# A change to a kernel

A Trainium2 kernel in raw Bass. Each change is traced through the code before it is run; then its result is given, and at the end why.

## The inputs

From the reference program:

~~~python
kernel_name = 'mk_perceiver_d1_seqx_r2_f9c0ec'
~~~

The reference program's inputs, by name, type and shape:

~~~text
x: float32 [2, 128, 512]
ctx_1024: float32 [2, 2048, 512]
mask_BxS2_bf0: bool [2, 2048]
L0_xattn_wq: float32 [512, 512]
L0_xattn_bq: float32 [512]
L0_xattn_wk: float32 [512, 512]
L0_xattn_bk: float32 [512]
L0_xattn_wv: float32 [512, 512]
L0_xattn_bv: float32 [512]
L0_xattn_wo: float32 [512, 512]
L0_xattn_bo: float32 [512]
L0_attn_Wq: float32 [512, 512]
L0_attn_bq: float32 [512]
L0_attn_Wk: float32 [512, 512]
L0_attn_bk: float32 [512]
L0_attn_Wv: float32 [512, 512]
L0_attn_bv: float32 [512]
L0_attn_Wo: float32 [512, 512]
L0_attn_bo: float32 [512]
L0_ffn_gate_w: float32 [8, 512]
L0_ffn_w1: float32 [8, 512, 512]
L0_ffn_b1: float32 [8, 512]
L0_ffn_w2: float32 [8, 512, 512]
L0_ffn_b2: float32 [8, 512]
L0_ffn_w3: float32 [8, 512, 512]
L0_ffn_b3: float32 [8, 512]
L0_ffn_sw1: float32 [512, 512]
L0_ffn_sb1: float32 [512]
L0_ffn_sw2: float32 [512, 512]
L0_ffn_sb2: float32 [512]
L0_ffn_sw3: float32 [512, 512]
L0_ffn_sb3: float32 [512]
~~~

## The kernel

This version passes the check below. Parts that the changes do not touch are left out, as marked.

~~~python
from contextlib import ExitStack
import concourse.bass as bass
from concourse import mybir
F32 = mybir.dt.float32
F32R = mybir.dt.float32r
U8 = mybir.dt.uint8
ALU = mybir.AluOpType
ACT = mybir.ActivationFunctionType
AX = mybir.AxisListType
P = 128
BANK = 512
B, T, D = 2, 128, 512
TOK = B * T
S2 = 2048
H, HD = 16, 32
IC = D // P
HPC = P // HD
SC = float(HD) ** -0.5
EPS = 1e-5
NEG = -1.0e30
STAGES = 2 * B
HS = H // 2
OC = HS // HPC
HW = OC * P
CK = 256
NCH = S2 // CK
KT = S2 // P
PAIRS = HS // 2
STEPS = KT // 2
STAGE_STEPS = PAIRS * STEPS
UNITS = 2 * HS
SCORES_AT = {0: 2, 1: 3, 3: 4, **{2 * (u - 3): u for u in range(5, UNITS)}}
EXP_AT = {1: 2, 2: 3, **{2 * (u - 3) + 2: u for u in range(4, UNITS)}}
SPLIT_W_AT = {5: 0, 9: 1}
SPLIT_C_AT = {13: 0, 17: 1}
FAC_AT = max(EXP_AT) + 1
LAG = 3
TB = 3
PTS = 3
PB = 4
KROWS = 3 * HD + 1
E = 8
NE = E + 1
GATE_STEPS = 3 + 6 * B
FC = 4
def perceiver_kernel(nc, x, ctxT, mask, xwT, xbias, awT, abias, rowbias, gateT,
                     w1, w3, w2, eb, eb2, out):
    q_dram = nc.dram_tensor("q_stack", [3 * HD, IC, HPC, TOK], F32, kind="Internal").ap()
    mask_dram = nc.dram_tensor("mask_row", [B, S2], F32, kind="Internal").ap()
    ctx = ExitStack()
    with ctx:
        def sb(name, shape, dt=F32, scope=ctx):
            return scope.enter_context(nc.sbuf_tensor(name, shape, dt))
        def sem(name):
            return ctx.enter_context(nc.semaphore(name))
        ident = sb("ident", [P, P])
        bias_x = sb("bias_x", [P, 3, IC])
        bias_a = sb("bias_a", [P, 3, IC])
        aT = sb("aT", [P, IC, TOK])
        stat = sb("stat", [P, B, 6])
        mv = sb("mv", [P, B, 2])
        std = sb("std", [P, B])
        rstd = sb("rstd", [P, B])
        epsc = sb("epsc", [P, 1])
        proj = ExitStack()
        wraw = sb("wraw", [P, 2, IC, HW], F32, proj)
        w_hi = sb("w_hi", [P, 2, IC, HW], F32R, proj)
        w_lo = sb("w_lo", [P, 2, IC, HW], F32R, proj)
# ... lines 69 to 71 left out
        x1 = sb("x1", [P, B, D])
        rb_x = sb("rb_x", [P, D])
        rb_a = sb("rb_a", [P, D])
        att = ExitStack()
        craw = sb("craw", [P, 2, IC, CK], F32, att)
        c_hi = sb("c_hi", [P, 2, IC, CK], F32R, att)
        c_lo = sb("c_lo", [P, 2, IC, CK], F32R, att)
        qst = sb("qst", [P, OC, HPC, T], F32R, att)
        kst = sb("kst", [P, OC, HPC, S2], F32R, att)
        v_hi = sb("v_hi", [P, KT, HW], F32R, att)
        v_lo = sb("v_lo", [P, KT, HW], F32R, att)
        pt_hi = sb("pt_hi", [P, PB, BANK], F32R, att)
        pt_lo = sb("pt_lo", [P, PB, BANK], F32R, att)
        nmx = sb("nmx", [P, OC, 2, HPC], F32, att)
        den = sb("den", [P, OC, 2, HPC], F32, att)
        fac = sb("fac", [P, OC, 2, HPC], F32, att)
        nmin = sb("nmin", [P, OC, HPC], F32, att)
        dsum = sb("dsum", [P, OC, HPC], F32, att)
        oraw = sb("oraw", [P, OC, 2, T], F32, att)
        prob = sb("prob", [P, 4, S2], F32, att)
        k_parts = [prob[:, 2 + n, :].rearrange("p (l o k) -> p l o k", l=2, o=OC) for n in range(2)]
        fac_rep = prob[:, 0, 0:UNITS * HD].rearrange("p (u d) -> p u d", u=UNITS)
        x_a = prob[:, 0, 0:B * D].rearrange("p (b d) -> p b d", b=B)
        xn_a = prob[:, 0, B * D:2 * B * D].rearrange("p (b d) -> p b d", b=B)
        xnT_a = prob[:, 1, 0:IC * TOK].rearrange("p (c t) -> p c t", c=IC)
        wq_a = prob[:, 2, 0:IC * D].rearrange("p (c d) -> p c d", c=IC)
        mask_u = aT[0:B, :, :].rearrange("p c t -> p (c t)").bitcast(U8)[:, 0:S2]
        mask_r = v_lo[0:B, 0:S2 // HW, :].rearrange("p k d -> p (k d)")
        mask_nan = sb("mask_nan", [B, 2], F32, att)
        q_hi = kst[:, 0, 0, 0:IC * TOK].rearrange("p (c t) -> p c t", c=IC)
        q_lo = kst[:, 0, 1, 0:IC * TOK].rearrange("p (c t) -> p c t", c=IC)
# ... lines 103 to 146 left out
        S = ctx.enter_context(nc.psum_tensor("S", [P, 4, BANK], F32))
        TP = ctx.enter_context(nc.psum_tensor("TP", [P, TB, BANK], F32))
        O = ctx.enter_context(nc.psum_tensor("O", [P, BANK], F32))
        mask_in, x_in, wq_in, bias_in = sem("mask_in"), sem("x_in"), sem("wq_in"), sem("bias_in")
        consts = sem("consts")
        ones_made = sem("ones_made")
        mask_made, mask_stored = sem("mask_made"), sem("mask_stored")
# ... lines 154 to 158 left out
        w_hi_made, w_made = sem("w_hi_made"), sem("w_made")
# ... lines 160 to 162 left out
        v_mm, v_hi_out, v_out = sem("v_mm"), sem("v_hi_out"), sem("v_out")
        q_stacked = sem("q_stacked")
        s_mm, nmx_made, exp_done = sem("s_mm"), sem("nmx_made"), sem("exp_done")
        t_mm, pt_hi_out, pt_out, pv_mm, o_out = sem("t_mm"), sem("pt_hi_out"), sem("pt_out"), sem("pv_mm"), sem("o_out")
        fac_step, fac_exp, fac_made, rb_mm = sem("fac_step"), sem("fac_exp"), sem("fac_made"), sem("rb_mm")
        o_normed, a_done = sem("o_normed"), sem("a_done")
        late_w = [sem(f"late_w{i}") for i in range(5)]
        x1_in, row_in, rb_v_in, ffn_small_in = sem("x1_in"), sem("row_in"), sem("rb_v_in"), sem("ffn_small_in")
        bo_added, oproj_mm, x1_done = sem("bo_added"), sem("oproj_mm"), sem("x1_done")
# ... lines 172 to 177 left out
        gate_mm, gate_step, gate_exp, combT_mm, combT_out, b2_mm, acc_step = (
            sem(n) for n in ("gate_mm", "gate_step", "gate_exp", "combT_mm", "combT_out", "b2_mm", "acc_step"))
        eraw_in = [sem(f"eraw_in_{n}") for n in ("w1", "w3", "w2")]
        e_hi_made, e_made = sem("e_hi_made"), sem("e_made")
        h_mm, silu_made, g_made, g_hi_made, g_split, y_mm = (
            sem(n) for n in ("h_mm", "silu_made", "g_made", "g_hi_made", "g_split", "y_mm"))
        out_stored = sem("out_stored")
        KST = 3 * 16
        QST = 2 * 16
        QSTORED = 3 * HPC * 16
        PROJ = [x for c in range(NCH - 2) for x in (("K", c), ("V", c))] + [
            ("K", NCH - 2), ("K", NCH - 1), ("V", NCH - 2), ("V", NCH - 1)]
        PROJ.insert(PROJ.index(("V", NCH // 2 + 1)) + 1, ("S", 0))
        PROJ.insert(PROJ.index(("K", NCH - 1)) + 1, ("S", 1))
        def unit(u):
            return 2 * (u // 4) + u % 2, u % 4 // 2
        def f32(ap):
            return ap.bitcast(F32)
        def all_stages(eng, first, stage):
            first()
            stage(0, False)
            with eng.Fori(1, STAGES - 1) as s:
                stage(s, False)
            stage(STAGES - 1, True)
        def all_experts(eng, expert):
            expert(0, 0, True, False)
            expert(1, 1, False, False)
            with eng.Fori(1, NE // 2) as k:
                expert(2 * k, 0, False, False)
                expert(2 * k + 1, 1, False, False)
            expert(NE - 1, 0, False, True)
        def e_hi(slot):
            return (e_hi0, e_hi1)[slot]
        def e_lo(slot):
            return (e_lo0, e_lo1)[slot]
# ... lines 213 to 221 left out
        def _(sp):
            def first():
                sp.dma_start(x_a, x.rearrange("b t d -> t b d")).then_inc(x_in, 16)
                sp.dma_start(wq_a, xwT[0]).then_inc(wq_in, 16)
                sp.dma_start(bias_x[:, :, :], xbias).then_inc(bias_in, 16)
                sp.dma_start(bias_a[:, :, :], abias).then_inc(bias_in, 16)
                sp.dma_start(mask_u, mask).then_inc(mask_in, 16)
                sp.wait_ge(mask_made, 5)
                sp.dma_start(mask_dram, f32(mask_r)).then_inc(mask_stored, 16)
                sp.wait_ge(q_lo_out, 2)
                for g in range(HPC):
                    for n, part in enumerate((q_hi, q_hi, q_lo)):
                        sp.dma_start(q_dram[n * HD:(n + 1) * HD, :, g, :],
                                     f32(part[g * HD:(g + 1) * HD])).then_inc(q_stored, 16)
                sp.wait_ge(mask_stored, 16)
                sp.wait_ge(q_stored, QSTORED)
            def stage(s, last):
                b, half = s // 2, s % 2
                for c in range(NCH):
                    if c == 0:
                        sp.wait_ge(s_mm, UNITS * s)
                        sp.dma_start(f32(qst[0:3 * HD, :, :, :]).rearrange("p o g t -> p (o g) t"),
                                     q_dram[:, bass.ds(half * OC, OC), :, bass.ds(b * T, T)].rearrange(
                                         "p o g t -> p (o g) t")).then_inc(q_stacked, 16)
                        sp.dma_start(f32(kst[3 * HD:KROWS, :, :, :]).rearrange("p o g k -> p (o g) k"),
                                     mask_dram[bass.ds(b, 1), :].unsqueeze(1).to_broadcast([1, HS, S2])
                                     ).then_inc(q_stacked, 16)
                    if c % 2:
                        sp.wait_ge(k_hi_out, s * NCH + c + 1)
                        for g in range(HPC):
                            rows = slice(g * HD, (g + 1) * HD)
                            for at, part in ((0, 0), (2 * HD, 0), (HD, 1)):
                                if g == 0 and part == 1:
                                    sp.wait_ge(k_out, s * NCH + c + 1)
                                sp.dma_start(f32(kst[at:at + HD, :, g, (c - 1) * CK:(c + 1) * CK]),
                                             k_parts[c // 2 % 2][rows, part]).then_inc(k_stacked[g][c // 2 % 2], 16)
# ... lines 258 to 268 left out
            def ffn_small():
                sp.dma_start(gw[:, :, :], gateT).then_inc(ffn_small_in, 16)
                sp.dma_start(ebs[:, :, :, :], eb).then_inc(ffn_small_in, 16)
                sp.dma_start(b2s[:, :], eb2).then_inc(ffn_small_in, 16)
            def expert(e, slot, first_one, last_one):
                for k, w in enumerate((w1, w3, w2)):
                    if not first_one:
                        sp.wait_ge(e_made, 3 * e + k - 2)
                    sp.dma_start(eraw[:, k], w[e] if isinstance(e, int) else w[bass.ds(e, 1)].rearrange(
                        "e p c d -> (e p) c d")).then_inc(eraw_in[k], 16)
                if first_one:
                    ffn_small()
            all_experts(sp, expert)
            sp.wait_ge(acc_step, B * (NE + 1))
            sp.dma_start(out.rearrange("b t d -> t b d"), x1[:, :, :]).then_inc(out_stored, 16)
            sp.wait_ge(out_stored, 16)
        @block.gpsimd
        def _(pool):
            def first():
                constants()
            def stage(s, last):
                if last:
                    return
                for n in range(2):
                    pool.wait_ge(w_hi_made, 2 * s + 3 + n)
                    nc.gpsimd.tensor_tensor(w_lo[:, n], wraw[:, n], f32(w_hi[:, n]), ALU.subtract).then_inc(w_made, 1)
                for c in range(2):
                    pool.wait_ge(c_hi_made, (s + 1) * NCH + c + 1)
                    nc.gpsimd.tensor_tensor(c_lo[:, c], craw[:, c], f32(c_hi[:, c]), ALU.subtract).then_inc(c01_made, 1)
            def constants():
                nc.gpsimd.memset(ident[:, :], 0.0).then_inc(consts, 1)
                nc.gpsimd.memset(epsc[:, :], EPS).then_inc(consts, 1)
                pool.wait_ge(consts, 2)
                nc.gpsimd.affine_select(out=ident[:, :], in_=ident[:, :], compare_op=ALU.not_equal, fill=1.0,
                                        base=0, pattern=[[-1, P]], channel_multiplier=1).then_inc(consts, 1)
            all_stages(pool, first, stage)
            pool.wait_ge(a_done, STAGES * OC)
            nc.gpsimd.memset(causal[:, :], 0.0).then_inc(consts, 1)
            pool.wait_ge(consts, 4)
            nc.gpsimd.affine_select(out=causal[:, :], in_=causal[:, :], compare_op=ALU.is_ge, fill=NEG,
                                    base=0, pattern=[[-1, T]], channel_multiplier=1).then_inc(consts, 1)
            for n in range(B * HPC):
                pool.wait_ge(ss_rd, n + 1)
                nc.gpsimd.tensor_tensor(sc_s[:, n], sc_s[:, n], srd[:, n, :].unsqueeze(2).to_broadcast([P, IC, T]),
                                        ALU.mult).then_inc(ss_normed, 1)
        @block.tensor
        def _(pe):
            def products(out_ap, a, b):
                for ic in range(IC):
                    (ah, al), (bh, bl) = a(ic), b(ic)
                    for n, (l, r) in enumerate(((ah, bh), (ah, bl), (al, bh))):
                        mm = nc.tensor.matmul(out_ap, l, r, start=(ic == 0 and n == 0),
                                              stop=(ic == IC - 1 and n == 2))
                return mm
            def plain(out_ap, a, b):
                for ic in range(IC):
                    mm = nc.tensor.matmul(out_ap, a(ic), b(ic), start=(ic == 0), stop=(ic == IC - 1))
                return mm
            def transpose_x(n, src):
                for b in range(B):
                    pe.wait_ge(ln_done, B * n + b + 1)
# ... lines 330 to 333 left out
            def first():
                pe.wait_ge(consts, 3)
                pe.wait_ge(ones_made, 1)
                transpose_x(0, xn_a)
                pe.wait_ge(wq_in, 16)
                pe.wait_ge(xT_out, B)
                for oc in range(IC):
                    mm = plain(S[:, oc // 2, (oc % 2) * TOK:(oc % 2 + 1) * TOK],
                               lambda ic: wq_a[:, ic, oc * P:(oc + 1) * P], lambda ic: xnT_a[:, ic, :])
                    if oc % 2:
                        mm.then_inc(q_mm, 1)
# ... lines 345 to 368 left out
            def scores(s, u):
                h, half = unit(u)
                if u == 0:
                    pe.wait_ge(q_stacked, QST * (s + 1))
                    pe.wait_ge(o_normed, s)
                half_in, all_in = KST * (NCH // 4 * s + 1), KST * (NCH // 4) * (s + 1)
                for g, n, count in {0: [(0, 0, half_in), (0, 1, half_in)], 1: [(1, 0, half_in), (1, 1, half_in)],
                                    2: [(0, 0, all_in), (0, 1, all_in)], 3: [(1, 0, all_in), (1, 1, all_in)],
                                    4: [(2, 0, all_in), (3, 0, all_in), (2, 1, half_in)],
                                    5: [(2, 1, all_in), (3, 1, all_in)]}.get(u, []):
                    pe.wait_ge(k_stacked[g][n], count)
                if u >= 2:
                    pe.wait_ge(exp_done, UNITS * s + u - 1)
                for n in range(2):
                    keys = slice((2 * half + n) * BANK, (2 * half + n + 1) * BANK)
                    mm = nc.tensor.matmul(S[:, 2 * (u % 2) + n, :], qst[0:KROWS, h // HPC, h % HPC, :],
                                          kst[0:KROWS, h // HPC, h % HPC, keys], start=True, stop=True)
                mm.then_inc(s_mm, 1)
            def transposes(s, g):
                p, j = g // STEPS, g % STEPS
                if j % (STEPS // 2) == 0:
                    pe.wait_ge(exp_done, UNITS * s + 4 * p + 4 * j // STEPS + 2)
                if g >= TB:
                    pe.wait_ge(pt_out, s * STAGE_STEPS + g - TB + 1)
                elif g == 0:
                    pe.wait_ge(k_out, (s + 1) * NCH)
                elif g == 2:
                    pe.wait_ge(v_out, s * NCH + NCH - 1)
                for k in range(2):
                    for hl in range(2):
                        kt = 2 * j + k
                        mm = nc.tensor.transpose(TP[:, g % TB, (2 * k + hl) * P:(2 * k + hl + 1) * P],
                                                 prob[:, (2 * p + hl) % 4, kt * P:(kt + 1) * P], ident[:, :])
                mm.then_inc(t_mm, 1)
            def times_v(s, g):
                p, j = g // STEPS, g % STEPS
                pe.wait_ge(pt_out, s * STAGE_STEPS + g + 1)
                if g == 0:
                    pe.wait_ge(v_out, (s + 1) * NCH)
                elif j == 0:
                    pe.wait_ge(o_out, s * PAIRS + p)
                cols, half = slice((p // 2) * P, (p // 2 + 1) * P), j // (STEPS // 2)
                for k in range(2):
                    kt, pc = 2 * j + k, slice(k * 2 * P, (k + 1) * 2 * P)
                    for n, (l, r) in enumerate(((v_hi, pt_hi), (v_hi, pt_lo), (v_lo, pt_hi))):
                        mm = nc.tensor.matmul(O[:, half * 2 * P:(half + 1) * 2 * P], l[:, kt, cols], r[:, g % PB, pc],
                                              start=(kt % (KT // 2) == 0 and n == 0),
                                              stop=(kt % (KT // 2) == KT // 2 - 1 and n == 2))
                mm.then_inc(pv_mm, 1)
            def stage(s, last):
                for what, n in PROJ:
                    {"K": project_k, "V": project_v, "S": scores}[what](s, n)
                for g in range(STAGE_STEPS + LAG):
                    if g < STAGE_STEPS:
                        if g % STEPS == LAG - 1 and g >= LAG:
                            times_v(s, g - LAG)
                        if g in SCORES_AT and g >= 2:
                            scores(s, SCORES_AT[g])
                        transposes(s, g)
                        if g < 2:
                            scores(s, SCORES_AT[g])
                    if g == STAGE_STEPS:
                        pe.wait_ge(fac_made, s + 1)
                        for n in range(2 * OC):
                            mm = nc.tensor.matmul(S[:, 0, n * P:(n + 1) * P],
                                                  fac_rep[:, n * HPC:(n + 1) * HPC, :].rearrange("p h d -> p (h d)"),
                                                  ident[:, :], start=True, stop=True)
                        mm.then_inc(rb_mm, 1)
                    if g >= LAG and (g >= STAGE_STEPS or g % STEPS != LAG - 1):
                        times_v(s, g - LAG)
            all_stages(pe, first, stage)
            for b in range(B):
                if b == 0:
                    pe.wait_ge(late_w[0], 16)
                    pe.wait_ge(a_done, STAGES // B * OC)
                else:
                    pe.wait_ge(a_done, STAGES * OC)
                plain(S[:, 1 + b, :], lambda ic: aT[:, ic, b * T:(b + 1) * T], lambda ic: wo_x[:, ic, :]).then_inc(oproj_mm, 1)
            transpose_x(1, xn)
            pe.wait_ge(xT_out, 2 * B)
# ... lines 449 to 545 left out
                                  lambda ic: (x3_hi[:, ic, :], x3_lo[:, ic, :]))
                mm.then_inc(h_mm, 1)
            def down(e, slot):
                pe.wait_ge(g_split, FC * e + FC)
                pe.wait_ge(e_made, 3 * e + 3)
                pe.wait_ge(acc_step, B * e)
                for b in range(B):
                    mm = products(S[:, 2 * slot + b, :],
                                  lambda ic: (g_hi[:, slot, ic, b * T:(b + 1) * T], g_lo[:, slot, ic, b * T:(b + 1) * T]),
                                  lambda ic: (e_hi(slot)[:, 2, ic, :], e_lo(slot)[:, 2, ic, :]))
                    mm.then_inc(y_mm, 1)
            def expert(e, slot, first_one, last_one):
                for f in range(FC):
                    if f == 2 and isinstance(e, int) and e == 1:
                        second_biases()
                    if f == 2 and not first_one:
                        down(e - 1, 1 - slot)
                    up(e, slot, f)
                    if f == 0 and first_one:
                        gate()
                    if f == 2 and first_one:
                        weights_transposed()
                if last_one:
                    down(e, slot)
            all_experts(pe, expert)
        @block.scalar
        def _(act):
# ... lines 573 to 584 left out
            def split_c(s, c):
                act.wait_ge(craw_in[c % 2], 16 * (s * (NCH // 2) + c // 2 + 1))
                nc.scalar.copy(c_hi[:, c % 2], craw[:, c % 2]).then_inc(c_hi_made, 1)
            def first():
                load_w(0)
                load_c(0, 0)
                load_c(0, 1)
                act.wait_ge(consts, 2)
                for b in range(B):
                    ln_sqrt(0, b)
                split_w(0, 0)
                split_w(0, 1)
                split_c(0, 0)
                split_c(0, 1)
                for n in range(2):
                    act.wait_ge(q_made, n + 1)
                    nc.scalar.copy(q_hi[:, 2 * n:2 * n + 2, :], q_raw[:, 2 * n:2 * n + 2, :]).then_inc(q_hi_out, 1)
            def exps(s, u):
                h, half = unit(u)
                act.wait_ge(nmx_made, s * UNITS + u + 1)
                if u == 0:
                    act.wait_ge(t_mm, s * STAGE_STEPS)
                elif u >= 8:
                    act.wait_ge(t_mm, s * STAGE_STEPS + (u // 4 - 1) * STEPS)
                at = slice(half * 2 * BANK, (half + 1) * 2 * BANK)
                one = (slice(None), h // HPC, half, slice(h % HPC, h % HPC + 1))
                nc.scalar.activation(prob[:, h % 4, at], S[:, 2 * (u % 2):2 * (u % 2) + 2, :].rearrange("p n k -> p (n k)"),
                                     ACT.Exp, bias=nmx[one], accum_out=den[one]).then_inc(exp_done, 1)
            def stage(s, last):
                for what, n in PROJ:
                    if what == "K":
                        if n + 2 < NCH or not last:
                            wait_chunk(act, s, n)
                            load_c(s + (n + 2) // NCH, (n + 2) % NCH)
                        if n == 1 and not last:
                            load_w(s + 1)
                    elif what == "V":
                        act.wait_ge(v_mm, s * NCH + n + 1)
                        src = TP[:, 2, :] if n % 2 == 0 else O[:, :]
                        nc.scalar.copy(v_hi[:, 2 * n:2 * n + 2, :].rearrange("p k d -> p (k d)"), src).then_inc(v_hi_out, 1)
                        if n + 2 < NCH:
                            split_c(s, n + 2)
                    elif what == "S":
                        exps(s, n)
                for g in range(STAGE_STEPS):
                    p, j = g // STEPS, g % STEPS
                    act.wait_ge(t_mm, s * STAGE_STEPS + g + 1)
                    if g >= PB:
                        act.wait_ge(pv_mm, s * STAGE_STEPS + g - PB + 1)
                    nc.scalar.copy(pt_hi[:, g % PB, :], TP[:, g % TB, :]).then_inc(pt_hi_out, 1)
                    if g in EXP_AT:
                        exps(s, EXP_AT[g])
                    if g == FAC_AT + 1:
                        act.wait_ge(fac_step, 5 * s + 2)
                        nc.scalar.activation(fac[:, :, :, :], fac[:, :, :, :], ACT.Exp).then_inc(fac_exp, 1)
                    if not last:
                        if g in SPLIT_W_AT:
                            split_w(s + 1, SPLIT_W_AT[g])
                        if g in SPLIT_C_AT:
                            split_c(s + 1, SPLIT_C_AT[g])
# ... lines 645 to 686 left out
            def expert(e, slot, first_one, last_one):
                for f in range(FC):
                    if f < 3 and not last_one and not (first_one and f < 2):
                        split_e(e + 1, 1 - slot, f)
                    act.wait_ge(h_mm, FC * e + f + 1)
                    act.wait_ge(ffn_small_in, 48)
                    nc.scalar.activation(silu[:, f % 2, :], up_bank(f)[:, 0:TOK], ACT.Silu,
                                         bias=ebs[:, 0, bass.ds(e, 1), f]).then_inc(silu_made, 1)
                    act.wait_ge(g_made, FC * e + f + 1)
                    if f == 0 and (not isinstance(e, int) or e >= 2):
                        act.wait_ge(y_mm, B * (e - 1))
                    nc.scalar.copy(g_hi[:, slot, f, :], gf[:, f % 2, :]).then_inc(g_hi_made, 1)
            all_experts(act, expert)
        @block.vector
        def _(dve):
# ... lines 702 to 717 left out
            def split_c(s, c):
                dve.wait_ge(c_hi_made, s * NCH + c + 1)
                nc.vector.tensor_tensor(c_lo[:, c % 2], craw[:, c % 2], f32(c_hi[:, c % 2]), ALU.subtract).then_inc(c01_made if c < 2 else c_made, 1)
            def first():
                nc.vector.memset(f32(qst[3 * HD:KROWS, :, :, :]), 1.0).then_inc(ones_made, 1)
                dve.wait_ge(x_in, 16)
                for b in range(B):
                    layer_norm(0, b, x_a, xn_a)
                for b in range(B):
                    transposed_out(0, b, xnT_a)
                split_w(0, 0)
                split_w(0, 1)
                split_c(0, 0)
                split_c(0, 1)
                dve.wait_ge(mask_in, 16)
                nc.vector.tensor_reduce(mask_nan[:, 0:1], mask_u, AX.X, ALU.min).then_inc(mask_made, 1)
                dve.wait_ge(mask_made, 1)
                nc.vector.tensor_scalar(mask_nan[:, 0:1], mask_nan[:, 0:1], -3.0e38, 10.0, ALU.mult, ALU.mult).then_inc(mask_made, 1)
                dve.wait_ge(mask_made, 2)
                nc.vector.tensor_tensor(mask_nan[:, 1:2], mask_nan[:, 0:1], mask_nan[:, 0:1], ALU.subtract).then_inc(mask_made, 1)
                dve.wait_ge(mask_made, 3)
                nc.vector.tensor_scalar(mask_r, mask_u, NEG, mask_nan[:, 1:2], ALU.mult, ALU.add).then_inc(mask_made, 2)
                dve.wait_ge(bias_in, 32)
                for n in range(2):
                    dve.wait_ge(q_mm, n + 1)
                    for o in range(2):
                        oc = 2 * n + o
                        i = nc.vector.tensor_scalar(q_raw[:, oc, :], S[:, n, o * TOK:(o + 1) * TOK],
                                                    bias_x[:, 0, oc:oc + 1], SC, ALU.add, ALU.mult)
                    i.then_inc(q_made, 1)
                for n in range(2):
                    dve.wait_ge(q_hi_out, n + 1)
                    nc.vector.tensor_tensor(q_lo[:, 2 * n:2 * n + 2, :], q_raw[:, 2 * n:2 * n + 2, :],
                                            f32(q_hi[:, 2 * n:2 * n + 2, :]), ALU.subtract).then_inc(q_lo_out, 1)
                dve.wait_ge(mask_stored, 16)
            def maximum(s, u):
                h, half = unit(u)
                if u == 0:
                    dve.wait_ge(exp_done, UNITS * s)
                dve.wait_ge(s_mm, s * UNITS + u + 1)
                nc.vector.tensor_reduce(nmx[:, h // HPC, half, h % HPC:h % HPC + 1],
                                        S[:, 2 * (u % 2):2 * (u % 2) + 2, :].rearrange("p n k -> p (n k)"),
                                        AX.X, ALU.max, negate=True).then_inc(nmx_made, 1)
            def outputs_out(s, p):
                dve.wait_ge(pv_mm, s * STAGE_STEPS + (p + 1) * STEPS)
                if p == 0:
                    dve.wait_ge(o_normed, s)
                for hl in range(2):
                    g = (2 * p + hl) % HPC
                    i = nc.vector.tensor_copy(oraw[g * HD:(g + 1) * HD, p // 2, :, :],
                                              O[g * HD:(g + 1) * HD, :].rearrange("p (i l t) -> p i l t", i=2, l=2)[:, :, hl, :])
                i.then_inc(o_out, 1)
            def factors_start(s):
                dve.wait_ge(exp_done, UNITS * (s + 1))
                nc.vector.tensor_tensor(nmin[:, :, :], nmx[:, :, 0, :], nmx[:, :, 1, :], ALU.min).then_inc(fac_step, 1)
                dve.wait_ge(fac_step, 5 * s + 1)
                nc.vector.tensor_tensor(fac[:, :, :, :], nmin[:, :, :].unsqueeze(2).to_broadcast([P, OC, 2, HPC]),
                                        nmx[:, :, :, :], ALU.subtract).then_inc(fac_step, 1)
            def factors_end(s):
                dve.wait_ge(fac_exp, s + 1)
                nc.vector.tensor_tensor(den[:, :, :, :], den[:, :, :, :], fac[:, :, :, :], ALU.mult).then_inc(fac_step, 1)
                dve.wait_ge(fac_step, 5 * s + 3)
                nc.vector.tensor_tensor(dsum[:, :, :], den[:, :, 0, :], den[:, :, 1, :], ALU.add).then_inc(fac_step, 1)
                dve.wait_ge(fac_step, 5 * s + 4)
                nc.vector.reciprocal(nmin[:, :, :], dsum[:, :, :]).then_inc(fac_step, 1)
                dve.wait_ge(fac_step, 5 * s + 5)
                dve.wait_ge(t_mm, s * STAGE_STEPS + (PAIRS - 1) * STEPS)
                for o in range(OC):
                    for i in range(2):
                        n = (2 * o + i) * HPC
                        f = nc.vector.tensor_tensor(fac_rep[:, n:n + HPC, :],
                                                    fac[:, o, i, :].unsqueeze(2).to_broadcast([P, HPC, HD]),
                                                    nmin[:, o, :].unsqueeze(2).to_broadcast([P, HPC, HD]), ALU.mult)
                f.then_inc(fac_made, 1)
            def stage(s, last):
                for what, n in PROJ:
                    if what == "K":
                        dve.wait_ge(k_mm, s * NCH + n + 1)
                        part = [k_parts[n // 2 % 2][:, l, :, (n % 2) * CK:(n % 2 + 1) * CK] for l in range(2)]
                        if n % 2 == 0 and n >= 4:
                            for g in range(HPC):
                                dve.wait_ge(k_stacked[g][n // 2 % 2], KST * (s * (NCH // 4) + n // 4))
                        elif n == 0:
                            dve.wait_ge(t_mm, s * STAGE_STEPS)
                        for o in range(OC):
                            i = nc.vector.tensor_scalar(part[0][:, o].bitcast(F32R), TP[:, n % 2, o * CK:(o + 1) * CK],
                                                        bias_x[:, 1, bass.ds((s % 2) * OC + o, 1)], None, ALU.add)
                        i.then_inc(k_hi_out, 1)
                        dve.wait_ge(k_hi_out, s * NCH + n + 1)
                        for o in range(OC):
                            i = nc.vector.scalar_tensor_tensor(part[1][:, o].bitcast(F32R), TP[:, n % 2, o * CK:(o + 1) * CK],
                                                               bias_x[:, 1, bass.ds((s % 2) * OC + o, 1)],
                                                               part[0][:, o], ALU.add, ALU.subtract)
                        i.then_inc(k_out, 1)
                    elif what == "V":
                        dve.wait_ge(v_hi_out, s * NCH + n + 1)
                        src = TP[:, 2, :] if n % 2 == 0 else O[:, :]
                        nc.vector.tensor_tensor(v_lo[:, 2 * n:2 * n + 2, :].rearrange("p k d -> p (k d)"), src,
                                                f32(v_hi[:, 2 * n:2 * n + 2, :]).rearrange("p k d -> p (k d)"),
                                                ALU.subtract).then_inc(v_out, 1)
                        if n + 2 < NCH:
                            split_c(s, n + 2)
                    elif what == "S":
                        maximum(s, n)
                for g in range(STAGE_STEPS):
                    p, j = g // STEPS, g % STEPS
                    if j == LAG - 1 and p > 0:
                        outputs_out(s, p - 1)
                    dve.wait_ge(pt_hi_out, s * STAGE_STEPS + g + 1)
                    nc.vector.tensor_tensor(pt_lo[:, g % PB, :], TP[:, g % TB, :], f32(pt_hi[:, g % PB, :]),
                                            ALU.subtract).then_inc(pt_out, 1)
                    if g in SCORES_AT:
                        maximum(s, SCORES_AT[g])
                    if g == FAC_AT:
                        factors_start(s)
                    if g == FAC_AT + 1:
                        factors_end(s)
                outputs_out(s, PAIRS - 1)
                dve.wait_ge(rb_mm, s + 1)
                dve.wait_ge(o_out, (s + 1) * PAIRS)
                nc.vector.tensor_tensor(oraw[:, :, :, :].rearrange("p o i t -> p (o i t)"), S[:, 0, :],
                                        oraw[:, :, :, :].rearrange("p o i t -> p (o i t)"), ALU.mult).then_inc(o_normed, 1)
                dve.wait_ge(o_normed, s + 1)
                for o in range(OC):
                    nc.vector.scalar_tensor_tensor(aT[:, bass.ds((s % 2) * OC + o, 1), bass.ds((s // 2) * T, T)],
                                                   oraw[:, o:o + 1, 0, :], bias_x[:, 2, bass.ds((s % 2) * OC + o, 1)],
                                                   oraw[:, o:o + 1, 1, :], ALU.add, ALU.add).then_inc(a_done, 1)
            all_stages(dve, first, stage)
            dve.wait_ge(x1_in, 16)
            dve.wait_ge(row_in, 32)
            nc.vector.tensor_tensor(x1[:, :, :], x1[:, :, :], rb_x[:, :].unsqueeze(1).to_broadcast([P, B, D]), ALU.add).then_inc(bo_added, 1)
            dve.wait_ge(bo_added, 1)
            for b in range(B):
                dve.wait_ge(oproj_mm, b + 1)
                nc.vector.tensor_tensor(x1[:, b, :], S[:, 1 + b, :], x1[:, b, :], ALU.add).then_inc(x1_done, 1)
                dve.wait_ge(x1_done, b + 1)
                layer_norm(1, b, x1, xn)
# ... lines 855 to 946 left out
            def expert(e, slot, first_one, last_one):
                for f in range(FC):
                    if f == 3 and first_one:
                        dve.wait_ge(combT_mm, 1)
                        nc.vector.tensor_copy(combT[:, :], S[0:NE, 0, 0:TOK]).then_inc(combT_out, 1)
                    dve.wait_ge(silu_made, FC * e + f + 1)
                    nc.vector.scalar_tensor_tensor(gf[:, f % 2, :], up_bank(f)[:, TOK:2 * TOK], ebs[:, 1, bass.ds(e, 1), f],
                                                   silu[:, f % 2, :], ALU.add, ALU.mult).then_inc(g_made, 1)
                    dve.wait_ge(g_hi_made, FC * e + f + 1)
                    nc.vector.tensor_tensor(g_lo[:, slot, f, :], gf[:, f % 2, :], f32(g_hi[:, slot, f, :]),
                                            ALU.subtract).then_inc(g_split, 1)
                    if f == 2 and isinstance(e, int) and e == 1:
                        second_biases()
                    if f == 2 and not first_one:
                        add_expert(e - 1, 1 - slot)
                    if f < 3 and not last_one and not (first_one and f < 2):
                        split_e(e + 1, 1 - slot, f)
                if last_one:
                    add_expert(e, slot)
            all_experts(dve, expert)
def kernel(**inputs):
# ... lines 968 to 974 left out
    def cols(v):
        return np.moveaxis(v.reshape(v.shape[:-1] + (IC, P)), -1, 0)
# ... lines 977 to 982 left out
    data = {
        "x": a["x"], "ctxT": ctxT, "mask": a["mask_BxS2_bf0"],
        "xwT": lin([x + "wq", x + "wk", x + "wv", x + "wo"]),
        "xbias": cols(np.stack([a[x + "bq"], a[x + "bk"], a[x + "bv"]])),
        "awT": lin([s + "Wq", s + "Wk", s + "Wv", s + "Wo"]),
        "abias": cols(np.stack([a[s + "bq"], a[s + "bk"], a[s + "bv"]])),
# ... lines 989 to 996 left out
    for name, v in data.items():
        v = np.ascontiguousarray(v)
        arrays[name] = v
        args.append(nc.dram_tensor(name, v.shape, mybir.dt.from_np(v.dtype), kind="ExternalInput").ap())
    args.append(nc.dram_tensor("out", (B, T, D), F32, kind="ExternalOutput").ap())
# ... lines 1002 to 1005 left out
~~~

## The check

Each version is built for the chip and then run in the instruction-level simulator with its race detector on. The run must end, and the outputs must be finite and agree with the reference within bounds. A version can fail by a data race, a semaphore race, a deadlock, NaN or inf, wrong values, a read of memory that it has not written, or a refusal by the build. The simulator fills memory that was never written with NaN and refuses most reads of bytes that still belong to an earlier tile.

## Change 1, to the kernel above

~~~diff
--- before.py
+++ after.py
@@ -62,6 +62,7 @@
         std = sb("std", [P, B])
         rstd = sb("rstd", [P, B])
         epsc = sb("epsc", [P, 1])
+        fold = sb("fold", [P, 2, P])
         proj = ExitStack()
         wraw = sb("wraw", [P, 2, IC, HW], F32, proj)
         w_hi = sb("w_hi", [P, 2, IC, HW], F32R, proj)
@@ -78,8 +79,7 @@
         c_lo = sb("c_lo", [P, 2, IC, CK], F32R, att)
         qst = sb("qst", [P, OC, HPC, T], F32R, att)
         kst = sb("kst", [P, OC, HPC, S2], F32R, att)
-        v_hi = sb("v_hi", [P, KT, HW], F32R, att)
-        v_lo = sb("v_lo", [P, KT, HW], F32R, att)
+        v_pk = sb("v_pk", [P, KT, HS, 2, HD], F32R, att)
         pt_hi = sb("pt_hi", [P, PB, BANK], F32R, att)
         pt_lo = sb("pt_lo", [P, PB, BANK], F32R, att)
         nmx = sb("nmx", [P, OC, 2, HPC], F32, att)
@@ -87,16 +87,16 @@
         fac = sb("fac", [P, OC, 2, HPC], F32, att)
         nmin = sb("nmin", [P, OC, HPC], F32, att)
         dsum = sb("dsum", [P, OC, HPC], F32, att)
-        oraw = sb("oraw", [P, OC, 2, T], F32, att)
+        oraw = sb("oraw", [P, PAIRS, 2, T], F32, att)
         prob = sb("prob", [P, 4, S2], F32, att)
         k_parts = [prob[:, 2 + n, :].rearrange("p (l o k) -> p l o k", l=2, o=OC) for n in range(2)]
-        fac_rep = prob[:, 0, 0:UNITS * HD].rearrange("p (u d) -> p u d", u=UNITS)
+        fac_rep = prob[:, 0, 0:2 * UNITS * HD].rearrange("p (a i l d) -> p a i l d", a=PAIRS, i=2, l=2)
         x_a = prob[:, 0, 0:B * D].rearrange("p (b d) -> p b d", b=B)
         xn_a = prob[:, 0, B * D:2 * B * D].rearrange("p (b d) -> p b d", b=B)
         xnT_a = prob[:, 1, 0:IC * TOK].rearrange("p (c t) -> p c t", c=IC)
         wq_a = prob[:, 2, 0:IC * D].rearrange("p (c d) -> p c d", c=IC)
         mask_u = aT[0:B, :, :].rearrange("p c t -> p (c t)").bitcast(U8)[:, 0:S2]
-        mask_r = v_lo[0:B, 0:S2 // HW, :].rearrange("p k d -> p (k d)")
+        mask_r = v_pk[0:B, 0:S2 // (2 * HW), :, :, :].rearrange("p k h n d -> p (k h n d)")
         mask_nan = sb("mask_nan", [B, 2], F32, att)
         q_hi = kst[:, 0, 0, 0:IC * TOK].rearrange("p (c t) -> p c t", c=IC)
         q_lo = kst[:, 0, 1, 0:IC * TOK].rearrange("p (c t) -> p c t", c=IC)
@@ -165,7 +165,8 @@
         s_mm, nmx_made, exp_done = sem("s_mm"), sem("nmx_made"), sem("exp_done")
         t_mm, pt_hi_out, pt_out, pv_mm, o_out = sem("t_mm"), sem("pt_hi_out"), sem("pt_out"), sem("pv_mm"), sem("o_out")
         fac_step, fac_exp, fac_made, rb_mm = sem("fac_step"), sem("fac_exp"), sem("fac_made"), sem("rb_mm")
-        o_normed, a_done = sem("o_normed"), sem("a_done")
+        o_normed, o_summed, fold_made, fold_mm, a_done = (
+            sem(n) for n in ("o_normed", "o_summed", "fold_made", "fold_mm", "a_done"))
         late_w = [sem(f"late_w{i}") for i in range(5)]
         x1_in, row_in, rb_v_in, ffn_small_in = sem("x1_in"), sem("row_in"), sem("rb_v_in"), sem("ffn_small_in")
         bo_added, oproj_mm, x1_done = sem("bo_added"), sem("oproj_mm"), sem("x1_done")
@@ -189,6 +190,7 @@
             ("K", NCH - 2), ("K", NCH - 1), ("V", NCH - 2), ("V", NCH - 1)]
         PROJ.insert(PROJ.index(("V", NCH // 2 + 1)) + 1, ("S", 0))
         PROJ.insert(PROJ.index(("K", NCH - 1)) + 1, ("S", 1))
+        PROJ.insert(PROJ.index(("V", 0)) + 1, ("fold", 0))
         def unit(u):
             return 2 * (u // 4) + u % 2, u % 4 // 2
         def f32(ap):
@@ -279,13 +281,15 @@
                 if first_one:
                     ffn_small()
             all_experts(sp, expert)
-            sp.wait_ge(acc_step, B * (NE + 1))
-            sp.dma_start(out.rearrange("b t d -> t b d"), x1[:, :, :]).then_inc(out_stored, 16)
-            sp.wait_ge(out_stored, 16)
+            for b in range(B):
+                sp.wait_ge(acc_step, B * NE + b + 1)
+                sp.dma_start(out[b], x1[:, b, :]).then_inc(out_stored, 16)
+            sp.wait_ge(out_stored, 16 * B)
         @block.gpsimd
         def _(pool):
             def first():
                 constants()
+                folding()
             def stage(s, last):
                 if last:
                     return
@@ -301,6 +305,16 @@
                 pool.wait_ge(consts, 2)
                 nc.gpsimd.affine_select(out=ident[:, :], in_=ident[:, :], compare_op=ALU.not_equal, fill=1.0,
                                         base=0, pattern=[[-1, P]], channel_multiplier=1).then_inc(consts, 1)
+            def folding():
+                nc.gpsimd.memset(fold[:, :, :], 0.0).then_inc(fold_made, 1)
+                pool.wait_ge(fold_made, 1)
+                pool.wait_ge(consts, 3)
+                for q in range(HPC):
+                    rows = slice(q * HD, (q + 1) * HD)
+                    for n in range(2):
+                        at = n * 2 * HD + q // 2 * HD
+                        nc.gpsimd.tensor_copy(fold[rows, n, at:at + HD], ident[rows, rows]).then_inc(fold_made, 1)
+                pool.wait_ge(fold_made, 1 + 2 * HPC)
             all_stages(pool, first, stage)
             pool.wait_ge(a_done, STAGES * OC)
             nc.gpsimd.memset(causal[:, :], 0.0).then_inc(consts, 1)
@@ -313,8 +327,9 @@
                                         ALU.mult).then_inc(ss_normed, 1)
         @block.tensor
         def _(pe):
-            def products(out_ap, a, b):
+            def products(out_ap, a, b, ready=lambda ic: None):
                 for ic in range(IC):
+                    ready(ic)
                     (ah, al), (bh, bl) = a(ic), b(ic)
                     for n, (l, r) in enumerate(((ah, bh), (ah, bl), (al, bh))):
                         mm = nc.tensor.matmul(out_ap, l, r, start=(ic == 0 and n == 0),
@@ -377,6 +392,8 @@
                                     4: [(2, 0, all_in), (3, 0, all_in), (2, 1, half_in)],
                                     5: [(2, 1, all_in), (3, 1, all_in)]}.get(u, []):
                     pe.wait_ge(k_stacked[g][n], count)
+                if u == 1:
+                    pe.wait_ge(a_done, OC * s)
                 if u >= 2:
                     pe.wait_ge(exp_done, UNITS * s + u - 1)
                 for n in range(2):
@@ -384,6 +401,16 @@
                     mm = nc.tensor.matmul(S[:, 2 * (u % 2) + n, :], qst[0:KROWS, h // HPC, h % HPC, :],
                                           kst[0:KROWS, h // HPC, h % HPC, keys], start=True, stop=True)
                 mm.then_inc(s_mm, 1)
+            def fold_outputs(s):
+                if isinstance(s, int) and s == 0:
+                    return
+                pe.wait_ge(fold_made, 1 + 2 * HPC)
+                pe.wait_ge(o_summed, s)
+                for n in range(2):
+                    mm = nc.tensor.matmul(S[:, 2, 0:OC * T].rearrange("p (o t) -> p o t", o=OC), fold[:, n, :],
+                                          oraw[:, :, 0, :].rearrange("p (o n) t -> p n o t", n=2)[:, n],
+                                          start=(n == 0), stop=(n == 1))
+                mm.then_inc(fold_mm, 1)
             def transposes(s, g):
                 p, j = g // STEPS, g % STEPS
                 if j % (STEPS // 2) == 0:
@@ -407,17 +434,21 @@
                     pe.wait_ge(v_out, (s + 1) * NCH)
                 elif j == 0:
                     pe.wait_ge(o_out, s * PAIRS + p)
-                cols, half = slice((p // 2) * P, (p // 2 + 1) * P), j // (STEPS // 2)
+                half = j // (STEPS // 2)
                 for k in range(2):
                     kt, pc = 2 * j + k, slice(k * 2 * P, (k + 1) * 2 * P)
-                    for n, (l, r) in enumerate(((v_hi, pt_hi), (v_hi, pt_lo), (v_lo, pt_hi))):
-                        mm = nc.tensor.matmul(O[:, half * 2 * P:(half + 1) * 2 * P], l[:, kt, cols], r[:, g % PB, pc],
-                                              start=(kt % (KT // 2) == 0 and n == 0),
-                                              stop=(kt % (KT // 2) == KT // 2 - 1 and n == 2))
+                    for n, pt in enumerate((pt_hi, pt_lo)):
+                        mm = nc.tensor.matmul(O[:, half * 2 * P:(half + 1) * 2 * P],
+                                              v_pk[:, kt, 2 * p:2 * p + 2, :, :].rearrange("p h n d -> p (h n d)"),
+                                              pt[:, g % PB, pc], start=(kt % (KT // 2) == 0 and n == 0),
+                                              stop=(kt % (KT // 2) == KT // 2 - 1 and n == 1))
                 mm.then_inc(pv_mm, 1)
             def stage(s, last):
                 for what, n in PROJ:
-                    {"K": project_k, "V": project_v, "S": scores}[what](s, n)
+                    if what == "fold":
+                        fold_outputs(s)
+                    else:
+                        {"K": project_k, "V": project_v, "S": scores}[what](s, n)
                 for g in range(STAGE_STEPS + LAG):
                     if g < STAGE_STEPS:
                         if g % STEPS == LAG - 1 and g >= LAG:
@@ -429,14 +460,16 @@
                             scores(s, SCORES_AT[g])
                     if g == STAGE_STEPS:
                         pe.wait_ge(fac_made, s + 1)
-                        for n in range(2 * OC):
-                            mm = nc.tensor.matmul(S[:, 0, n * P:(n + 1) * P],
-                                                  fac_rep[:, n * HPC:(n + 1) * HPC, :].rearrange("p h d -> p (h d)"),
-                                                  ident[:, :], start=True, stop=True)
+                        for p in range(PAIRS):
+                            for i in range(2):
+                                mm = nc.tensor.matmul(S[:, p // 2, (2 * (p % 2) + i) * T:(2 * (p % 2) + i + 1) * T],
+                                                      fac_rep[:, p, i, :, :].rearrange("p l d -> p (l d)"),
+                                                      ident[:, :], start=True, stop=True)
                         mm.then_inc(rb_mm, 1)
                     if g >= LAG and (g >= STAGE_STEPS or g % STEPS != LAG - 1):
                         times_v(s, g - LAG)
             all_stages(pe, first, stage)
+            fold_outputs(STAGES)
             for b in range(B):
                 if b == 0:
                     pe.wait_ge(late_w[0], 16)
@@ -546,13 +579,15 @@
                                   lambda ic: (x3_hi[:, ic, :], x3_lo[:, ic, :]))
                 mm.then_inc(h_mm, 1)
             def down(e, slot):
-                pe.wait_ge(g_split, FC * e + FC)
                 pe.wait_ge(e_made, 3 * e + 3)
                 pe.wait_ge(acc_step, B * e)
+                def inner_ready(ic):
+                    pe.wait_ge(g_split, FC * e + ic + 1)
                 for b in range(B):
                     mm = products(S[:, 2 * slot + b, :],
                                   lambda ic: (g_hi[:, slot, ic, b * T:(b + 1) * T], g_lo[:, slot, ic, b * T:(b + 1) * T]),
-                                  lambda ic: (e_hi(slot)[:, 2, ic, :], e_lo(slot)[:, 2, ic, :]))
+                                  lambda ic: (e_hi(slot)[:, 2, ic, :], e_lo(slot)[:, 2, ic, :]),
+                                  *([inner_ready] if b == 0 else []))
                     mm.then_inc(y_mm, 1)
             def expert(e, slot, first_one, last_one):
                 for f in range(FC):
@@ -599,6 +634,7 @@
                 for n in range(2):
                     act.wait_ge(q_made, n + 1)
                     nc.scalar.copy(q_hi[:, 2 * n:2 * n + 2, :], q_raw[:, 2 * n:2 * n + 2, :]).then_inc(q_hi_out, 1)
+                act.wait_ge(mask_stored, 16)
             def exps(s, u):
                 h, half = unit(u)
                 act.wait_ge(nmx_made, s * UNITS + u + 1)
@@ -621,7 +657,8 @@
                     elif what == "V":
                         act.wait_ge(v_mm, s * NCH + n + 1)
                         src = TP[:, 2, :] if n % 2 == 0 else O[:, :]
-                        nc.scalar.copy(v_hi[:, 2 * n:2 * n + 2, :].rearrange("p k d -> p (k d)"), src).then_inc(v_hi_out, 1)
+                        nc.scalar.copy(v_pk[:, 2 * n:2 * n + 2, :, 0, :],
+                                       src.rearrange("p (k h d) -> p k h d", k=2, h=HS)).then_inc(v_hi_out, 1)
                         if n + 2 < NCH:
                             split_c(s, n + 2)
                     elif what == "S":
@@ -760,12 +797,10 @@
                                         AX.X, ALU.max, negate=True).then_inc(nmx_made, 1)
             def outputs_out(s, p):
                 dve.wait_ge(pv_mm, s * STAGE_STEPS + (p + 1) * STEPS)
-                if p == 0:
-                    dve.wait_ge(o_normed, s)
                 for hl in range(2):
-                    g = (2 * p + hl) % HPC
-                    i = nc.vector.tensor_copy(oraw[g * HD:(g + 1) * HD, p // 2, :, :],
-                                              O[g * HD:(g + 1) * HD, :].rearrange("p (i l t) -> p i l t", i=2, l=2)[:, :, hl, :])
+                    rows = slice(hl * 2 * HD, (hl + 1) * 2 * HD)
+                    i = nc.vector.tensor_copy(oraw[rows, p, :, :],
+                                              O[rows, :].rearrange("p (i l t) -> p i l t", i=2, l=2)[:, :, hl, :])
                 i.then_inc(o_out, 1)
             def factors_start(s):
                 dve.wait_ge(exp_done, UNITS * (s + 1))
@@ -784,10 +819,11 @@
                 dve.wait_ge(t_mm, s * STAGE_STEPS + (PAIRS - 1) * STEPS)
                 for o in range(OC):
                     for i in range(2):
-                        n = (2 * o + i) * HPC
-                        f = nc.vector.tensor_tensor(fac_rep[:, n:n + HPC, :],
-                                                    fac[:, o, i, :].unsqueeze(2).to_broadcast([P, HPC, HD]),
-                                                    nmin[:, o, :].unsqueeze(2).to_broadcast([P, HPC, HD]), ALU.mult)
+                        f = nc.vector.tensor_tensor(
+                            fac_rep[:, 2 * o:2 * o + 2, i, :, :],
+                            fac[:, o, i, :].rearrange("p (a l) -> p a l", l=2).unsqueeze(3).to_broadcast([P, 2, 2, 2 * HD]),
+                            nmin[:, o, :].rearrange("p (a l) -> p a l", l=2).unsqueeze(3).to_broadcast([P, 2, 2, 2 * HD]),
+                            ALU.mult)
                 f.then_inc(fac_made, 1)
             def stage(s, last):
                 for what, n in PROJ:
@@ -812,13 +848,14 @@
                     elif what == "V":
                         dve.wait_ge(v_hi_out, s * NCH + n + 1)
                         src = TP[:, 2, :] if n % 2 == 0 else O[:, :]
-                        nc.vector.tensor_tensor(v_lo[:, 2 * n:2 * n + 2, :].rearrange("p k d -> p (k d)"), src,
-                                                f32(v_hi[:, 2 * n:2 * n + 2, :]).rearrange("p k d -> p (k d)"),
-                                                ALU.subtract).then_inc(v_out, 1)
+                        nc.vector.tensor_tensor(v_pk[:, 2 * n:2 * n + 2, :, 1, :], src.rearrange("p (k h d) -> p k h d", k=2, h=HS),
+                                                f32(v_pk[:, 2 * n:2 * n + 2, :, 0, :]), ALU.subtract).then_inc(v_out, 1)
                         if n + 2 < NCH:
                             split_c(s, n + 2)
                     elif what == "S":
                         maximum(s, n)
+                    elif what == "fold":
+                        folded_out(s)
                 for g in range(STAGE_STEPS):
                     p, j = g // STEPS, g % STEPS
                     if j == LAG - 1 and p > 0:
@@ -835,14 +872,22 @@
                 outputs_out(s, PAIRS - 1)
                 dve.wait_ge(rb_mm, s + 1)
                 dve.wait_ge(o_out, (s + 1) * PAIRS)
-                nc.vector.tensor_tensor(oraw[:, :, :, :].rearrange("p o i t -> p (o i t)"), S[:, 0, :],
-                                        oraw[:, :, :, :].rearrange("p o i t -> p (o i t)"), ALU.mult).then_inc(o_normed, 1)
+                nc.vector.tensor_tensor(oraw[:, :, :, :].rearrange("p a i t -> p (a i t)"),
+                                        S[:, 0:2, :].rearrange("p n k -> p (n k)"),
+                                        oraw[:, :, :, :].rearrange("p a i t -> p (a i t)"), ALU.mult).then_inc(o_normed, 1)
                 dve.wait_ge(o_normed, s + 1)
+                nc.vector.tensor_tensor(oraw[:, :, 0, :], oraw[:, :, 0, :], oraw[:, :, 1, :], ALU.add).then_inc(o_summed, 1)
+            def folded_out(s):
+                if isinstance(s, int) and s == 0:
+                    return
+                half, b = (s + 1) % 2, (s - 1) // 2
+                dve.wait_ge(fold_mm, s)
                 for o in range(OC):
-                    nc.vector.scalar_tensor_tensor(aT[:, bass.ds((s % 2) * OC + o, 1), bass.ds((s // 2) * T, T)],
-                                                   oraw[:, o:o + 1, 0, :], bias_x[:, 2, bass.ds((s % 2) * OC + o, 1)],
-                                                   oraw[:, o:o + 1, 1, :], ALU.add, ALU.add).then_inc(a_done, 1)
+                    nc.vector.tensor_scalar(aT[:, bass.ds(half * OC + o, 1), bass.ds(b * T, T)],
+                                            S[:, 2, o * T:(o + 1) * T].unsqueeze(1), bias_x[:, 2, bass.ds(half * OC + o, 1)],
+                                            None, ALU.add).then_inc(a_done, 1)
             all_stages(dve, first, stage)
+            folded_out(STAGES)
             dve.wait_ge(x1_in, 16)
             dve.wait_ge(row_in, 32)
             nc.vector.tensor_tensor(x1[:, :, :], x1[:, :, :], rb_x[:, :].unsqueeze(1).to_broadcast([P, B, D]), ALU.add).then_inc(bo_added, 1)
~~~

### Trace

1. Hunks in order.
- `fold` [P,2,P] F32 is added (1024 B).
- `v_hi`/`v_lo` become `v_pk` [P,16,8,2,32].
- `oraw` grows to [P,4,2,T]; `fac_rep` grows to 1024 columns of `prob` slot 0; `mask_r` now lies in `v_pk`.
- Semaphores `o_summed`, `fold_made`, `fold_mm` are new.
- `PROJ` gets `("fold", 0)` after `("V", 0)`.
- The output store is split per b.
- Pool gains `folding`. `products` gains `ready`.
- `scores` u=1 gains a wait on `a_done`. `fold_outputs` uses PSUM `S` bank 2.
- `times_v` uses two products instead of three. The rb matmuls fill `S` banks 0 and 1.
- `down` waits on `g_split` per ic. ACT's `first` waits on `mask_stored`; ACT and DVE write `v_pk`.
- `outputs_out` loses its `o_normed` wait and writes 64-row blocks. `factors_end` has new shapes.
- The stage tail and `folded_out` replace the direct `aT` write.

2. Space. `v_pk` holds 8192 floats, equal to the old pair. Growth is 1024 + 2048 = 3072 B. Printed persistent small tensors: 512+96+4096+48+16+8+8+4+1024 = 5812. `proj` is 24576. The `att` list is 24576+4096+65536+32768+16384+4096+32768 = 180224, plus 192+64+8 = 264. That makes 210876 B without x1/rb_x/rb_a (8192 B). Adding those to the version before gives 215996, over the about 208 KiB that the Trainium skill gives as usable. The passing build therefore suggests that they overlay `proj`, which is a separate ExitStack. Lines 69 to 71, where that would be settled, are left out. On that reading 210876 leaves about 1,900 B. The later phase's total (lines 103 to 146) cannot be formed. Some risk stays.

3. Does the packing compute the same product? The stationary operand `v_pk[:, kt, 2 * p:2 * p + 2, :, :]` has 2·2·32 = 128 columns: output row = l·64 + n·32 + d, n=0 hi, n=1 lo. The moving operand has 256 columns (l, t), half a bank. With `pt_hi` and `pt_lo` each row block holds v_part·(hi+lo). Rows 0:64 with l=0 and rows 64:128 with l=1 are what `outputs_out` copies: `O[rows, :]...[:, :, hl, :]` is [64,2,128] into `oraw[rows, p, :, :]`. Starts 0 and 64 are legal quadrant starts. The start flag fires at kt 0 and 8, n=0; the second clears bits of a half already finished. Stop is at n==1, the last of two. This closes.

4. Factors. `fac_rep` is a=4, i=2, l=2, d=64, 1024 columns. For o=1, i=0 the output is pairs 2:4, shape [P,2,2,64]; `fac[:, o, i, :]` split (a l) gives head 4o+2a+l, matching pair 2o+a. The operands need at most three free dims, as `nmin...to_broadcast([P, OC, 2, HPC])` already used. The matmul against `ident` gives row l·64+d at column t. Pair 3, i=1 goes to bank 1, columns 384:512, flat 896:1024, the same as `oraw` (a i t): 3·256+128 = 896. Is slot 0 free for columns 512:1023? Pair 3 uses heads 6 and 7, slots 2 and 3, and `t_mm` ≥ s·32+24 covers pair 2. The next writer, `exps(s+1, 0)`, needs `nmx_made` from a maximum that waited on a later `s_mm`; matmuls complete in order per the Trainium skill (TensorE), so the rb reads are over. Closed.

5. Bank 1 is newly written by rb. Its earlier reader was an even unit's exp; `fac_made` follows `dve.wait_ge(exp_done, UNITS * (s + 1))`. Its next writer `scores(s+1, 0)` waits `o_normed`. After the last stage, `plain(S[:, 1 + b, ...` with b=0 waits only `a_done` 4, but `fold_outputs(STAGES)` ahead of it waits `o_summed` 4, which follows the multiply that read bank 1. Closed.

6. Fold values. Block q has l = q//2; column `at` = 64n + 32(q//2). The moving operand for n takes pairs a = 2o+n, so head 4o+2n+l lands at rows 32(2n+l). Hi and lo rows sum there; the unused columns are zero from the memset. For q=3, n=1: at = 96, ending at 128. Output is [P,2,128], 256 columns of one bank, start n=0, stop n=1, fp32 both sides. `fold` is complete on PE's `pe.wait_ge(fold_made, 1 + 2 * HPC)` = 9. The Pool copies wait for `fold_made` 1 and `consts` 3, so both memset and identity have landed, as the skill's warning about Q7 cores demands.

7. Counts. Stage 0: fold skipped on PE and DVE; the tail makes `o_summed` 1. Stage 1 (Fori): PE waits 1, `fold_mm` becomes 1, DVE waits 1 and writes half (1+1)%2=0, b=0. Stage 2: half 1, b 0. Stage 3: half 0, b 1. Final call, 4: half 1, b 1. `a_done` is 2, 4, 6, 8. `scores(s,1)` waits 2s: 0, 2, 4, 6, all already promised by the fold earlier in `PROJ`. ACT has no branch for "fold" and skips it. No cycle appears: besides Pool's `fold_made`, PE's fold needs only DVE's previous tail, whose `rb_mm` and `pv_mm` are issued before. The unseen waits of `project_k` and `project_v` cannot be judged.

8. Bank 2 order. Fold writes after `o_summed`, hence after all 16 exps. DVE reads after `fold_mm`. Scores u=1 writes after `a_done`. At the end oproj b=1 uses bank 2 after `a_done` 8; b=0 uses bank 1 while DVE may read bank 2, different banks. Closed.

9. `oraw` reuse: was the removed `o_normed` wait needed? In stage s ≥ 1, `folded_out` on DVE waits `fold_mm` s, which means PE finished reading and had waited `o_summed` s. `outputs_out(s,0)` comes later on the same queue. The in-place add waits `o_normed` s+1. Closed by `dve.wait_ge(fold_mm, s)`.

10. Mask. 4·512 = 2048 elements, contiguous, kt 0..3, now covering hi slots that ACT writes at V 0 and V 1. ACT's new `act.wait_ge(mask_stored, 16)` precedes the stages; DVE retains its wait. Could that block? The store needs `mask_made` 5 from DVE, whose earlier `split_c` needs only ACT copies already issued. Closed. `v_pk` hi is read by DVE after `v_hi_out`; PE reads after `v_out` (s+1)·8. Chunk 7 ends at kt 15.

11. `down`. At b=0 the ic waits are 4e+1..4e+4, ending at the old count, before each use; b=1 inherits them on the in-order PE. DVE raises `g_split` after `g_hi_made`, so both halves are covered.

12. Store. `acc_step` totals 20, the old bound; b=0 waits 19, b=1 waits 20. `add_expert` is left out, so that its last two increments are in b order with one per b is not shown; `down` counting B per expert fits. Two stores on `out_stored` wait for the full 32.

13. Users of memory overlaying `att` in left-out lines may gate on `o_normed`, while `oraw` is now read later by PE. No printed line shows that; the Pool's waits on `a_done` 8 are later than the fold.

14. Forecast: no printed line yields a fault. The riskiest new access is the fold matmul's write to bank 2 and read of `oraw`, closed by `o_summed`, `fold_mm` and `a_done`. Remaining doubt is space and left-out waits. A pass is expected.

Verdict before the run: it passes the check (chance of passing: 85 in 100).

### Result

The version passed the check.

## Why change 1 passed

A near version failed with a data race:

~~~text
RaceCondition: Serialization hazard (Pool instruction with Q7 core 0 reading SBUF partitions 32-47 then Pool instruction with Q7 core 2 reading SBUF partitions 32-47): the earlier instruction is Pool instruction #13 and engine Pool is only synchronized with Pool instructions through #9 when the current instruction issues; two Q7 cores both reading, or both writing, the same 16 SBUF partitions at the same time can corrupt data and hang the Pool engine (seen on trn2 hardware). Make the Pool engine wait for the earlier instruction's completion before it issues the current one.
Earlier instruction:
[cut]
~~~

From that version to this one:

~~~diff
--- before.py
+++ after.py
@@ -315,4 +315,5 @@
                         at = n * 2 * HD + q // 2 * HD
                         nc.gpsimd.tensor_copy(fold[rows, n, at:at + HD], ident[rows, rows]).then_inc(fold_made, 1)
+                pool.wait_ge(fold_made, 1 + 2 * HPC)
             all_stages(pool, first, stage)
             pool.wait_ge(a_done, STAGES * OC)
~~~

The easiest place to break is the hand-over from `folding()` to the Pool `stage`. Each `tensor_copy(fold[rows, n, at:at + HD], ident[rows, rows])` starts at partition 32q. Because Pool cores are counted from the operand's start, core 0 reads partitions 32-47 in the q=1 copies. The next Pool compute work is `tensor_tensor(w_lo[:, n], wraw[:, n], f32(w_hi[:, n]), ...)`, which starts at 0, so its core 2 reads 32-47. Its wait, `w_hi_made`, counts ScalarE work and says nothing about the copies.

The near version lacks only `pool.wait_ge(fold_made, 1 + 2 * HPC)`. Its message names exactly this shape: core 0, then core 2, both reading 32-47, with the earlier instruction not waited for. The pair is likely a q=1 copy and the first `w_lo` subtraction, since the message is cut before naming them. The deciding rule comes from the message: two Q7 cores may not both read the same 16 partitions at once. The wait for 9 (one memset, eight copies) restores the order.

Among themselves the copies use disjoint partitions or the same core. The memset and `affine_select` before them are covered by `fold_made` 1 and `consts` 3. The printed Pool instructions of the earlier kernel all start at partition 0, so there each core keeps its own partitions.

On a chip. No chip run of this version is shown, and a pass in the simulator leaves that open.

The trace in hindsight. The forecast was right. Steps 3 to 9 decided it, with packing, counts and the fold's bank order holding on recount. Step 6 checked what precedes the Pool copies, but no step examined which Pool instructions follow them, where the near version fails.

Step 5 is false in "waits only `a_done` 4": the b=0 branch also has `pe.wait_ge(late_w[0], 16)`. Its closure through `o_summed` still stands.

Step 2 guessed at an overlay from left-out lines; the build settles that the space fits. Step 12 rested on the left-out `add_expert`, and step 13 on unseen users of the memory; the pass settles both for the simulator only.

To carry over. When a change adds Pool compute instructions that start at a partition other than 0, work out which Q7 core touches which 16 partitions there and in the Pool instructions before and after. Where the cores differ, check for a Pool wait on the earlier instruction's completion, since a wait on another engine's semaphore need not cover it.
